# A change to a kernel

A Trainium2 kernel in raw Bass. Each change is traced through the code before it is run; then its result is given, and at the end why.

## The inputs

The reference program's inputs, by name, type and shape:

~~~text
L0_attn_x: float32 [2, 2048, 256]
L0_attn_Wq: float32 [256, 256]
L0_attn_bq: float32 [256]
L0_attn_Wk: float32 [256, 256]
L0_attn_bk: float32 [256]
L0_attn_Wv: float32 [256, 256]
L0_attn_bv: float32 [256]
L0_attn_Wo: float32 [256, 256]
L0_attn_bo: float32 [256]
L0_ffn_w_g: float32 [256, 8]
L0_ffn_c_fc: float32 [8, 256, 1024]
L0_ffn_c_proj: float32 [8, 1024, 256]
L0_c: float32 [2, 256]
L0_wmod: float32 [256, 1536]
~~~

## The kernel

This version passes the check below. Parts that the changes do not touch are left out, as marked.

~~~python
from contextlib import ExitStack
import numpy as np
import concourse.bass as bass
from concourse import mybir
B, T, D = 2, 2048, 256
N = B * T
H, DH = 16, 16
BH = B * H
NE, HID = 8, 1024
P = 128
TT = N // P
KC = D // P
CAP = int(2 * 1.25 * N / NE)
CAP += CAP % 2
SLOTS = NE * CAP
BLK = 256
NB = CAP // BLK
assert NB * BLK == CAP
TRASH = SLOTS + BLK
XROWS = TRASH + 2 * N
EPS = 1e-5
QT = 8
UQ = QT * P
NKT = T // P
VW = 32
KS = 6 * DH
PRO = 65
ROUTER_AT = 33000
PU = 33
def adaln_block(nc, x, wqk, bqk, wv, bv, wo, bo, wg, cfc, cproj, c, wmod, trig, consts, out):
    f32, bf16, i32, f32r = mybir.dt.float32, mybir.dt.bfloat16, mybir.dt.int32, mybir.dt.float32r
    ALU, ACT, AX = mybir.AluOpType, mybir.ActivationFunctionType, mybir.AxisListType
    qs = nc.dram_tensor("q_parts", [BH, 3 * DH, T], bf16, kind="Internal").ap()
    ks = nc.dram_tensor("k_parts", [BH, 3 * DH, T], bf16, kind="Internal").ap()
    os_ = nc.dram_tensor("o_heads", [BH, DH + 1, T], f32, kind="Internal").ap()
    linv = nc.dram_tensor("inv_sums", [BH, T], f32, kind="Internal").ap()
    xe = nc.dram_tensor("x_slots", [XROWS, D], f32, kind="Internal").ap()
    ye = nc.dram_tensor("y_slots", [SLOTS, D], f32, kind="Internal").ap()
    ctx = ExitStack()
    with ctx:
        def sb(name, shape, dt=f32, stack=ctx):
            return stack.enter_context(nc.sbuf_tensor(name, shape, dt))
        def sem(name):
            return ctx.enter_context(nc.semaphore(name))
# ... lines 45 to 51 left out
        GA, GB, CB, SB = range(4)
# ... lines 53 to 63 left out
        att = ExitStack()
        vall = sb("vall", [P, BH, NKT, DH + 1], stack=att)
        stk = sb("stk", [P, 4, T], bf16, att)
        qmx, kmx = stk[0:KS, 0:2, :], stk[0:KS, 2:4, :]
        qex = sb("qex", [KS + 3, 2, T], bf16, att)
        kex = sb("kex", [KS + 3, 2, T], bf16, att)
        vst = sb("vst", [P, 2, NKT, VW], stack=att)
        pr = sb("pr", [P, 4, UQ], stack=att)
        osb = sb("osb", [P, 2, 256], stack=att)
        zero = osb[:].rearrange("p a n -> p (a n)")
        mxp = sb("mxp", [P, 2, QT, 4], stack=att)
        nm = sb("nm", [P, 2, QT], stack=att)
        nmr = sb("nmr", [P, 2, 2, QT], stack=att)
        nil = sb("nil", [P, QT], stack=att)
        nmp = sb("nmp", [P, 2, 3, QT], bf16, att)
        nms = sb("nms", [3 * QT, 2, P], bf16, att)
# ... lines 80 to 101 left out
        ls = sb("ls", [P, 256], stack=epi)
        cxT = sb("cxT", [P, KC, T], stack=epi)
# ... lines 104 to 129 left out
        ps = ctx.enter_context(nc.psum_tensor("ps", [P, 8, 512], f32))
        bank = [ps[:, b, :] for b in range(8)]
        names = """c_in w_in x_in0 x_in1 x_in2 x_in3 zero_set zero_out v_one
            sil_exp sil_rep modc_mm bc_mm mod_done dch pch ach std_in std_out xn_done xT_mm hT_done
            qk_mm qk_used v_mm v_used r_done hi_done mid_in mid_done lo_in lo_done parts_out0 parts_out1 idb
            mxld0 mxld1 exld0 exld1 item mxfree nm_done nmp_done shift0 shift1
            vst_done st_mm p_done pv_mm o_done oout0 oout1
            bo_mm bo_done l_in l_rec l_out lb_in cx_pool cx_dve wo_mm x1_done xn2_done h2_dve h2_pool
            h2T_mm h2T_done lg_mm lg_out
            ex_in ex_done oh_done cum_mm idx_done slots_in wt_in wt_hi wt_done xr_in0 xr_in1 tx_mm xT_hi xT_sb
            fc_mm hh_done ht_done hl_done pj_mm y_done y_out0 y_out1 g_in0 g_in1 g_in2 g_in3 comb out_done""".split()
        S = {n: sem(n) for n in names}
        block = ctx.enter_context(nc.Block())
        def turned(i, u):
            if isinstance(i, int) and 4 * i + u == 0:
                return 33
            quiet = isinstance(i, int) and 4 * i + u == 2 * BH - 1
            return v1(i, 4 * PU, PRO + PU * (u - 1) + (1 if quiet else 11))
        def v1(i, a, c_):
            return i * a + c_
        NBODY = BH // 2
        SPLIT = NBODY // B
        TB = TT // B
        @block.sync
        def _(sp):
# ... lines 155 to 170 left out
            ZN = TRASH // P * D // 512
# ... lines 172 to 183 left out
            for par in range(2):
                sp.wait_ge(S[f"parts_out{par}"], 4 * 12 * 16)
            def load_stacks(qd, kd, par, head, sm):
                for dst, scr, q in ((qd, qs, True), (kd, ks, False)):
                    sp.dma_start(dst[0:48, par, :], scr[head, :, :]).then_inc(sm, 16)
                    src = scr[head, 0:32, :] if q else scr[head, 16:48, :]
                    sp.dma_start(dst[48:80, par, :], src).then_inc(sm, 16)
                    src = scr[head, 0:16, :] if q else scr[head, 32:48, :]
                    sp.dma_start(dst[80:96, par, :], src).then_inc(sm, 16)
            def shift(par, half, count):
                sp.wait_ge(S["mxfree"], count)
                dst = qex[KS:KS + 3, par, UQ * half:UQ * half + UQ].rearrange("r (t q) -> r t q", t=QT)
                sp.dma_start(dst, nms[:, half, :]).then_inc(S[f"shift{half}"], 16)
            load_stacks(qmx, kmx, 0, 0, S["mxld0"])
            load_stacks(qmx, kmx, 1, 1, S["mxld1"])
            load_stacks(qex, kex, 0, 0, S["exld0"])
            shift(0, 0, turned(0, 0))
            def body(i, last):
                for n in range(2):
                    head = i * 2 + n
                    final = last and n == 1
                    if not last:
                        sp.wait_ge(S["item"], v1(i, 4 * PU, PRO + 2 * PU * n))
                        load_stacks(qmx, kmx, n, i * 2 + (n + 2), S[f"mxld{n}"])
                    if not final:
                        if n or not isinstance(i, int):
                            sp.wait_ge(S["st_mm"], v1(i, 64, 32 * n))
                        load_stacks(qex, kex, 1 - n, i * 2 + (n + 1), S[f"exld{1 - n}"])
                    shift(n, 1, turned(i, 2 * n + 1))
                    for half in range(2):
                        if half == 1 and not final:
                            pass
                        sp.wait_ge(S["o_done"], v1(i, 4, 2 * n + half + 1))
                        for g in range(4):
                            q0 = UQ * half + 256 * g
                            sp.dma_start(os_[head, :, q0:q0 + 256],
                                         osb[32 * g:32 * g + DH + 1, half, :]).then_inc(S[f"oout{half}"], 16)
                        if half == 0 and not final:
                            shift(1 - n, 0, turned(i, 2 * n + 2))
            with sp.Fori(0, NBODY - 1) as i:
                body(i, False)
            body(NBODY - 1, True)
            sp.wait_ge(S["slots_in"], 2 * TT * 16)
            def load_rows_at(par, blk):
                sp.dma_start(xr[:, par], xe.rearrange("(g t p) d -> g p t d", p=P, t=2)[blk]) \
                    .then_inc(S[f"xr_in{par}"], 16)
            load_rows_at(0, 0)
            load_rows_at(1, 1)
            def moe_body(i, last):
                for e in range(2):
                    for b in range(NB):
                        n = e * NB + b
                        if not (last and n >= 2 * NB - 1):
                            sp.wait_ge(S["tx_mm"], v1(i, 2 * NB, n + 1))
                            load_rows_at(n % 2, i * (2 * NB) + (n + 2))
                        sp.wait_ge(S["y_done"], v1(i, 4 * NB, 2 * n + 2))
                        sp.dma_start(ye.rearrange("(g t p) d -> g p t d", p=P, t=2)[i * (2 * NB) + n],
                                     yb[:, n % 2]).then_inc(S[f"y_out{n % 2}"], 16)
# ... lines 242 to 251 left out
        def _(dve):
            V = nc.vector
            chain = [0]
            def link(ins):
                chain[0] += 1
                ins.then_inc(S["dch"], 1)
                dve.wait_ge(S["dch"], chain[0])
# ... lines 259 to 288 left out
            V.tensor_copy(rep[:, :, 0, :], bv_s[:].unsqueeze(2).broadcast_to([P, KC, P])).then_inc(S["bo_done"], 1)
            dve.wait_ge(S["bo_mm"], 1)
            link(V.tensor_tensor(bob[:], bank[5][:, 0:D], bob[:], ALU.add))
            def norm_std(k, n0, n1):
                V.tensor_scalar(std[:, n0:n1], mv[:, n0:n1, 1], EPS, None, ALU.add).then_inc(S["std_in"], 1)
                dve.wait_ge(S["std_out"], k)
                link(V.reciprocal(rstd[:, n0:n1], std[:, n0:n1]))
# ... lines 296 to 301 left out
            def normed(g):
                if g >= 2:
                    dve.wait_ge(S["xT_mm"], 2 * (g - 1))
                for t in range(4):
                    n = 4 * g + t
                    V.tensor_scalar(xn[:, g % 2, t, :], xs[:, n, :], mv[:, n, 0:1], rstd[:, n:n + 1],
                                    ALU.subtract, ALU.mult).then_inc(S["xn_done"], 1)
            normed(0)
            dve.wait_ge(S["w_in"], 128)
            for g in range(8):
# ... lines 312 to 318 left out
                for s in range(2):
# ... lines 320 to 327 left out
                    link(V.tensor_tensor(rq[:, g % 2, 2 * s + 1], tq[:, 2], tq[:, 3], ALU.add))
                    V.engine_nop().then_inc(S["r_done"], 1) if False else None
                V.memset(stats[:, 0, 0:1], 0.0).then_inc(S["r_done"], 1)
            def reduce_item(i, c_, q, kq, par, first_of_unit, units_before):
                dve.wait_ge(S["item"], v1(i, 4 * PU, c_ + 1))
                if first_of_unit and (units_before is not None):
                    dve.wait_ge(S["nm_done"], units_before)
                V.reduce_max(mxp[:, par, q, kq:kq + 1], bank[4 + c_ % 2], AX.X).then_inc(S["mxfree"], 1)
            def unit_max(i, c_, par, count):
                dve.wait_ge(S["mxfree"], v1(i, 4 * PU, c_ + 1))
                V.tensor_reduce(nm[:, par, :], mxp[:, par], AX.X, ALU.max, negate=True).then_inc(S["nm_done"], 1)
            for k in range(32):
                reduce_item(0, k, k // 4, k % 4, 0, False, None)
            unit_max(0, 31, 0, 0)
            dve.wait_ge(S["item"], 33)
            V.tensor_copy(nms[:, 0, :], bank[4].bitcast(bf16)[0:3 * QT, 0:P]).then_inc(S["mxfree"], 1)
            for k in range(32):
                reduce_item(0, 33 + k, k // 4, k % 4, 1, False, None)
            unit_max(0, 64, 1, 0)
            def att_body(i, last):
                for u in range(4):
                    base = PRO + PU * u
                    quiet = last and u >= 2
                    for k in range(32):
                        if k == 10 and not (last and u == 3):
                            c_ = base + (0 if quiet else 10)
                            dve.wait_ge(S["item"], v1(i, 4 * PU, c_ + 1))
                            par = (u + 1) % 2
                            src = bank[4 + c_ % 2].bitcast(bf16)[0:3 * QT, 0:P]
                            heads = (u + 1) // 2
                            dve.wait_ge(S[f"shift{par}"], v1(i, 32, 16 * heads)) \
                                if (heads or not isinstance(i, int)) else None
                            V.tensor_copy(nms[:, par, :], src).then_inc(S["mxfree"], 1)
                        if not quiet:
                            c_ = base + k + (k >= 10)
                            if k == 0:
                                dve.wait_ge(S["nm_done"], v1(i, 4, u + 1))
                            reduce_item(i, c_, k // 4, k % 4, u % 2, False, None)
                        if u == 1 and k == 16 and isinstance(i, int) and i == SPLIT:
                            inv_sums(0)
                    if not quiet:
                        dve.wait_ge(S["nmp_done"], v1(i, 4, u + 1))
                        unit_max(i, base + 32, u % 2, 0)
            def inv_sums(b):
                dve.wait_ge(S["l_in"], 16 * (b + 1))
                V.reciprocal(ls[:], ls[:]).then_inc(S["l_rec"], 1)
            def batch_end(b):
                for t in range(TB * b, TB * b + TB):
                    dve.wait_ge(S["wo_mm"], t + 1)
                    y = t2[:, t % 2]
                    link(V.tensor_tensor(y[:, 0, :], bank[4 + t % 2][:, 0:D], bob[:], ALU.add))
                    link(V.tensor_tensor(y[:, 1, :], y[:, 0, :], bc[:, GA, b], ALU.mult))
                    V.tensor_tensor(xs[:, t, :], xs[:, t, :], y[:, 1, :], ALU.add).then_inc(S["x1_done"], 1)
                    dve.wait_ge(S["x1_done"], t + 1)
                    link(V.bn_stats(stats[:, t, :], xs[:, t, :]))
                    link(V.bn_aggr(mv[:, t, :], stats[:, t, :]))
                norm_std(2 + b, TB * b, TB * b + TB)
                for t in range(TB * b, TB * b + TB):
                    y = t2[:, t % 2]
                    if t % 2 and t > 1:
                        dve.wait_ge(S["h2_pool"], t // 2)
                    V.tensor_scalar(y[:, 0, :], xs[:, t, :], mv[:, t, 0:1], rstd[:, t:t + 1],
                                    ALU.subtract, ALU.mult).then_inc(S["xn2_done"], 1)
                    if t % 2 == 0:
                        dve.wait_ge(S["xn2_done"], t + 1)
                        link(V.tensor_tensor(y[:, 1, :], y[:, 0, :], bc[:, CB, b], ALU.mult))
                        V.tensor_tensor(h2[:, t, :], y[:, 1, :], bc[:, SB, b], ALU.add).then_inc(S["h2_dve"], 1)
                dve.wait_ge(S["lg_mm"], TB * b + TB)
                V.tensor_copy(lg[:, TB * b:TB * b + TB, :],
                              bank[6][:, 0:TB * NE].rearrange("p (t e) -> p t e", e=NE)).then_inc(S["lg_out"], 1)
# ... lines 398 to 406 left out
            V.tensor_tensor(cxT[:, 0, :], cxT[:, 0, :], lT[:, 0, :], ALU.mult).then_inc(S["cx_dve"], 1)
# ... lines 408 to 412 left out
            def over_e(a):
                return a.unsqueeze(2).broadcast_to([P, TT, NE])
            def over_t(a):
                return a.unsqueeze(1).broadcast_to([P, TT, NE])
            def pick(k, src):
                link(V.tensor_reduce(m12[:, k, :], src, AX.X, ALU.max))
                link(V.tensor_tensor(lw2[:], src, over_e(m12[:, k, :]), ALU.is_equal))
                link(V.tensor_tensor(lw2[:], lw2[:], over_t(iota_m8), ALU.mult))
                link(V.tensor_reduce(rk[:, 0, k, :], lw2[:], AX.X, ALU.min))
                link(V.tensor_tensor(oh[:, k], over_t(iota_m8), over_e(rk[:, 0, k, :]), ALU.is_equal))
# ... lines 423 to 464 left out
            def low_parts(i, n):
                for hf in range(2):
                    dve.wait_ge(S["ht_done"], v1(i, 4 * NB, 2 * n + hf + 1))
                    V.tensor_tensor(hdp[1][:, n % 2, 4 * hf:4 * hf + 4, :], hd[:, hf],
                                    hdp[0][:, n % 2, 4 * hf:4 * hf + 4, :].bitcast(f32), ALU.subtract) \
                        .then_inc(S["hl_done"], 1)
            def xt_out(i, n):
                dve.wait_ge(S["tx_mm"], v1(i, 2 * NB, n + 1))
                if not (isinstance(i, int) and i * 2 * NB + n < 2):
                    dve.wait_ge(S["fc_mm"], v1(i, 4 * NB, 2 * (n - 1)))
                src = bank[6 + n % 2].rearrange("p (k s) -> p k s", k=KC)
                V.tensor_copy(xTp[0][:, n % 2], src).then_inc(S["xT_hi"], 1)
                dve.wait_ge(S["xT_hi"], v1(i, 2 * NB, n + 1))
                V.tensor_tensor(xTp[1][:, n % 2], src, xTp[0][:, n % 2].bitcast(f32), ALU.subtract) \
                    .then_inc(S["xT_sb"], 1)
            def y_out(i, n):
                for t in range(2):
                    dve.wait_ge(S["pj_mm"], v1(i, 4 * NB, 2 * n + t + 1))
                    if t == 0 and not (isinstance(i, int) and i * 2 * NB + n < 2):
                        dve.wait_ge(S[f"y_out{n % 2}"], v1(i, 16 * NB, 16 * (n // 2)))
                    V.tensor_copy(yb[:, n % 2, t, :], bank[4 + t][:, 0:D]).then_inc(S["y_done"], 1)
            xt_out(0, 0)
            def moe_body(i, last):
                for n in range(2 * NB):
                    low_parts(i, n)
                    if not (last and n == 2 * NB - 1):
                        xt_out(i, n + 1)
                    y_out(i, n)
# ... lines 493 to 505 left out
        def _(act):
            A = nc.scalar
# ... lines 508 to 511 left out
            for g in range(8 + 1):
                if g < 8:
                    b = g // 4
                    for k in range(KC):
                        act.wait_ge(S["xT_mm"], 2 * g + k + 1)
                        if g >= 2:
                            act.wait_ge(S["v_mm"], g - 1)
                        if g == 0:
                            act.wait_ge(S["mod_done"], 1)
                        A.activation(hT[:, g % 2, k, :], bank[k], ACT.Identity, scale=modc[:, 1, k, b:b + 1],
                                     bias=modc[:, 0, k, b:b + 1]).then_inc(S["hT_done"], 1)
                if g >= 1:
                    m = g - 1
                    act.wait_ge(S["v_mm"], m + 1)
                    b, k0 = m // 4, m % 4 * 4
                    if m == 0:
                        act.wait_ge(S["v_one"], 4)
                    for j in range(2):
                        src = bank[6 + j].rearrange("p (t h d) -> p t h d", t=2, h=H)
                        for t in range(2):
                            A.activation(vall[:, b * H:(b + 1) * H, k0 + 2 * j + t, 0:DH], src[:, t],
                                         ACT.Copy).then_inc(S["v_used"], 1)
                    act.wait_ge(S["r_done"], m + 1)
                    if m >= 2:
                        act.wait_ge(S[f"parts_out{m % 2}"], 12 * 16 * (m // 2))
                    if m == 0:
                        act.wait_ge(S["bc_mm"], 4)
                    A.activation(parts[:, m % 2, 0], rq[:, m % 2], ACT.Copy).then_inc(S["hi_done"], 1)
                    act.wait_ge(S["mid_in"], m + 1)
                    A.activation(parts[:, m % 2, 1], rq[:, m % 2], ACT.Copy).then_inc(S["mid_done"], 1)
                    act.wait_ge(S["lo_in"], m + 1)
                    A.activation(parts[:, m % 2, 2], rq[:, m % 2], ACT.Copy).then_inc(S["lo_done"], 1)
            def exp_step(i, c_):
                act.wait_ge(S["st_mm"], v1(i, 64, c_ + 1))
                if not (isinstance(i, int) and i == 0 and c_ < 4):
                    act.wait_ge(S["pv_mm"], v1(i, 64, c_ - 3))
                s = c_ % 2
                A.activation(pr[:, c_ % 4, :], ps[:, 2 * s:2 * s + 2, :].rearrange("p a n -> p (a n)"), ACT.Exp,
                             scale=0.25).then_inc(S["p_done"], 1)
            def att_body(i, last, split=False):
                for u in range(4):
                    for k in range(NKT):
                        if not ((last or split) and u == 3 and k >= NKT - 2):
                            exp_step(i, NKT * u + k + 2)
                    act.wait_ge(S["pv_mm"], v1(i, 64, NKT * (u + 1)))
                    if not (isinstance(i, int) and i == 0 and u < 2):
                        act.wait_ge(S[f"oout{u % 2}"], v1(i, 128, 64 * (u // 2)))
                    A.activation(osb[:, u % 2, :], bank[6 + u % 2][:, 0:256], ACT.Copy).then_inc(S["o_done"], 1)
            def batch_end(b):
                n0 = TB * b
                act.wait_ge(S["std_in"], 2 + b)
                A.activation(std[:, n0:n0 + TB], std[:, n0:n0 + TB], ACT.Sqrt).then_inc(S["std_out"], 1)
                for t in range(n0, n0 + TB):
                    act.wait_ge(S["h2T_mm"], t + 1)
                    if t >= 2:
                        act.wait_ge(S["lg_mm"], t - 1)
                    A.activation(h2T[:, t % 2], bank[4 + t % 2][:, 0:D].rearrange("p (k n) -> p k n", k=KC),
                                 ACT.Copy).then_inc(S["h2T_done"], 1)
            act.wait_ge(S["zero_out"], 16 * (TRASH // P * D // 512))
            exp_step(0, 0)
            exp_step(0, 1)
# ... lines 573 to 582 left out
            batch_end(1)
            act.wait_ge(S["ex_in"], 1)
            A.activation(lw[:], lw2[:], ACT.Exp).then_inc(S["ex_done"], 1)
            def gelu(i, n):
                for hf in range(2):
                    act.wait_ge(S["fc_mm"], v1(i, 4 * NB, 2 * n + hf + 1))
                    if hf == 0 and not (isinstance(i, int) and i * 2 * NB + n < 2):
                        act.wait_ge(S["pj_mm"], v1(i, 4 * NB, 2 * (n - 1)))
                    src = ps[:, 2 * hf:2 * hf + 2, :].rearrange("p a n -> p (a n)")
                    A.activation(hdp[0][:, n % 2, 4 * hf:4 * hf + 4, :].rearrange("p m s -> p (m s)"), src,
                                 ACT.Gelu).then_inc(S["hh_done"], 1)
                    if not (isinstance(i, int) and i * 2 * NB + n < 1):
                        act.wait_ge(S["hl_done"], v1(i, 4 * NB, 2 * (n - 1) + hf + 1))
                    act.wait_ge(S["hh_done"], v1(i, 4 * NB, 2 * n + hf + 1))
                    A.activation(hd[:, hf].rearrange("p m s -> p (m s)"), src, ACT.Gelu).then_inc(S["ht_done"], 1)
# ... lines 598 to 603 left out
        def _(pool):
            G = nc.gpsimd
            for g in range(8):
# ... lines 607 to 609 left out
                G.tensor_tensor(rq[:, g % 2], rq[:, g % 2], parts[:, g % 2, 1], ALU.subtract).then_inc(S["lo_in"], 1)
            def split_max(i, count, par):
                if not (isinstance(i, int) and i == 0 and count <= 2):
                    pool.wait_ge(S["mxfree"], turned(i, count - 3))
                pool.wait_ge(S["nm_done"], v1(i, 4, count))
                chn = lambda ins, k: (ins.then_inc(S["pch"], 1), pool.wait_ge(S["pch"], v1(i, 16, 4 * (count - 1) + k)))
                chn(G.tensor_tensor(nmp[:, par, 0], nm[:, par], nil[:], ALU.add), 1)
                chn(G.tensor_tensor(nmr[:, par, 0], nm[:, par], nmp[:, par, 0], ALU.subtract), 2)
                chn(G.tensor_tensor(nmp[:, par, 1], nmr[:, par, 0], nil[:], ALU.add), 3)
                chn(G.tensor_tensor(nmr[:, par, 1], nmr[:, par, 0], nmp[:, par, 1], ALU.subtract), 4)
                G.tensor_tensor(nmp[:, par, 2], nmr[:, par, 1], nil[:], ALU.add).then_inc(S["nmp_done"], 1)
            def stage_values(i, n, head):
                G.tensor_copy(vst[:, n, :, 0:DH + 1], vall[:, head]).then_inc(S["vst_done"], 1)
            pool.wait_ge(S["v_used"], 32)
            pool.wait_ge(S["v_one"], 4)
            stage_values(0, 0, 0)
            split_max(0, 1, 0)
            split_max(0, 2, 1)
            def att_body(i, last):
                for n in range(2):
                    if not (last and n == 1):
                        if not (isinstance(i, int) and i == 0 and n == 0):
                            pool.wait_ge(S["pv_mm"], v1(i, 64, 32 * n))
                        stage_values(i, 1 - n, i * 2 + (n + 1))
                    for half in range(2):
                        if not last or n == 0:
                            split_max(i, 2 * n + half + 3, half)
                        if isinstance(i, int) and i == SPLIT:
                            if n == 0 and half == 0:
                                load_sums(0)
                            elif n == 0:
                                load_outputs(0)
                            else:
                                normalise(0, n - 1 + half, range(4))
            def load_sums(b):
                for half in range(2):
                    pool.wait_ge(S[f"oout{half}"], (b + 1) * H * 4 * 16)
                pool.dma_start(ls[:], os_[b * H:(b + 1) * H, DH, :]).then_inc(S["l_in"], 16)
            def load_outputs(b):
                pool.wait_ge(S["l_rec"], b + 1)
                pool.dma_start(linv[b * H:(b + 1) * H, :], ls[:]).then_inc(S["l_out"], 16)
                pool.wait_ge(S["l_out"], 16 * (b + 1))
                if b:
                    pool.wait_ge(S["wo_mm"], TB * b)
                for k in range(KC):
                    h0 = b * H + 8 * k
                    pool.dma_start(cxT[:, k, :], os_[h0:h0 + 8, 0:DH, :]).then_inc(S["lb_in"], 16)
                    pool.dma_start(lT[:, k, :], linv[h0:h0 + 8, :].unsqueeze(1).broadcast_to([8, DH, T])) \
                        .then_inc(S["lb_in"], 16)
            def normalise(b, k, quarters):
                pool.wait_ge(S["lb_in"], 2 * 16 * KC * (b + 1))
                for q in quarters:
                    part = slice(512 * q, 512 * q + 512)
                    G.tensor_tensor(cxT[:, k, part], cxT[:, k, part], lT[:, k, part], ALU.mult) \
                        .then_inc(S["cx_pool"], 1)
            def batch_end(b):
                for t in range(TB * b + 1, TB * b + TB, 2):
                    pool.wait_ge(S["xn2_done"], t + 1)
                    y = t2[:, 1]
                    G.tensor_tensor(y[:, 1, :], y[:, 0, :], bc[:, CB, b], ALU.mult).then_inc(S["ach"], 1)
                    pool.wait_ge(S["ach"], t // 2 + 1)
                    G.tensor_tensor(h2[:, t, :], y[:, 1, :], bc[:, SB, b], ALU.add).then_inc(S["h2_pool"], 1)
            w1v = cfc.rearrange("e (k p) n -> e p k n", p=P)
            w2v = cproj.rearrange("e (k p) n -> e p k n", p=P)
            def load_weights(e):
                if e:
                    pool.wait_ge(S["wt_done"], 2 * e)
                pool.dma_start(stg[:, 0, :].rearrange("p (k n) -> p k n", k=KC), w1v[e]).then_inc(S["wt_in"], 16)
                pool.dma_start(stg[:, 1, :].rearrange("p (k n) -> p k n", n=D), w2v[e]).then_inc(S["wt_in"], 16)
            def split_weights(e):
                pool.wait_ge(S["wt_in"], 32 * (e + 1))
                if e >= 2:
                    pool.wait_ge(S["pj_mm"], 2 * NB * (e - 1))
                for j, w in enumerate((w1p, w2p)):
                    hi, lo = (w[c_][:, e % 2].rearrange("p k n -> p (k n)") for c_ in range(2))
                    G.tensor_copy(hi, stg[:, j, :]).then_inc(S["wt_hi"], 1)
                    pool.wait_ge(S["wt_hi"], 2 * e + j + 1)
                    G.tensor_tensor(lo, stg[:, j, :], hi.bitcast(f32), ALU.subtract).then_inc(S["wt_done"], 1)
            att_body(0, False)
            with pool.Fori(1, SPLIT) as i:
                att_body(i, False)
            att_body(SPLIT, False)
            batch_end(0)
            with pool.Fori(SPLIT + 1, NBODY - 1) as i:
                att_body(i, False)
            att_body(NBODY - 1, True)
            load_sums(1)
            load_outputs(1)
            normalise(1, 1, range(2, 4))
            pool.wait_ge(S["o_done"], 2 * BH)
            pool.wait_ge(S["lb_in"], 2 * 16 * KC * B)
            load_weights(0)
            batch_end(1)
# ... lines 703 to 714 left out
            for par in range(2):
                pool.wait_ge(S[f"y_out{par}"], NE * NB // 2 * 16)
            for t in range(TT):
                if t >= 4:
# ... lines 719 to 724 left out
        def _(pe):
            M = nc.tensor.matmul
# ... lines 727 to 735 left out
            for j, src in ((GA, 2), (GB, 5), (CB, 4), (SB, 3)):
# ... lines 737 to 740 left out
                m.then_inc(S["bc_mm"], 1)
            pe.wait_ge(S["bo_done"], 1)
            for k in range(KC):
                m = M(bank[5][:, 0:D], rep[:, k, 0, :], wo_s[:, k, :], start=(k == 0), stop=(k == KC - 1))
            m.then_inc(S["bo_mm"], 1)
            pe.wait_ge(S["mod_done"], 1)
            pe.wait_ge(S["w_in"], 128)
# ... lines 748 to 767 left out
                    for k in range(KC):
                        m = M(bank[6 + t // 2][:, D * (t % 2):D * (t % 2) + D], hT[:, g % 2, k, P * t:P * t + P],
                              wv_s[:, k, :], start=(k == 0), stop=(k == KC - 1))
                m.then_inc(S["v_mm"], 1)
            def score(i, par, item, q, kq, free):
                if free:
                    pe.wait_ge(S["mxfree"], v1(i, 4 * PU, item - 1))
                M(bank[4 + item % 2], qmx[:, par, P * q:P * q + P], kmx[:, par, 512 * kq:512 * kq + 512],
                  start=True, stop=True).then_inc(S["item"], 1)
            def turn(i, item, par, count):
                pe.wait_ge(S["nmp_done"], v1(i, 4, count))
                pe.wait_ge(S["mxfree"], v1(i, 4 * PU, item - 1))
                nc.tensor.transpose(bank[4 + item % 2].bitcast(bf16)[0:3 * QT, 0:P],
                                    nmp[:, par].rearrange("p c t -> p (c t)"), identb[:]).then_inc(S["item"], 1)
            def scoresT(i, c_):
                n, half, k = c_ // 32 % 2, c_ // NKT % 2, c_ % NKT
                if not (isinstance(i, int) and i == 0 and c_ < 2):
                    pe.wait_ge(S["p_done"], v1(i, 64, c_ - 1))
                s = c_ % 2
                for j in range(2):
                    q0 = UQ * half + 512 * j
                    m = M(bank[2 * s + j], kex[:, n, P * k:P * k + P], qex[:, n, q0:q0 + 512], start=True, stop=True)
                m.then_inc(S["st_mm"], 1)
            def unit_ready(i, c_):
                n, half = c_ // 32 % 2, c_ // NKT % 2
                if half == 0:
                    pe.wait_ge(S[f"exld{n}"], v1(i, 96, 96 * (c_ // 64 + 1)))
                pe.wait_ge(S[f"shift{half}"], v1(i, 32, 16 * (c_ // 32 + 1)))
            def weigh(i, c_):
                n, unit, k = c_ // 32 % 2, c_ // NKT % 2, c_ % NKT
                pe.wait_ge(S["p_done"], v1(i, 64, c_ + 1))
                if k == 0 and not (isinstance(i, int) and i == 0 and c_ < 32):
                    pe.wait_ge(S["o_done"], v1(i, 4, c_ // NKT - 1))
                if k == 0 and unit == 0:
                    pe.wait_ge(S["vst_done"], v1(i, 2, n + 1))
                for g in range(4):
                    m = M(bank[6 + unit][32 * g:32 * g + VW, 0:256], vst[:, n, k, :],
                          pr[:, c_ % 4, 256 * g:256 * g + 256], start=(k == 0), stop=(k == NKT - 1),
                          tile_position=(0, 32 * g))
                m.then_inc(S["pv_mm"], 1)
            pe.wait_ge(S["mxld0"], 96)
            pe.wait_ge(S["idb"], 1)
            pe.wait_ge(S["r_done"], 8)
            for k in range(32):
                score(0, 0, k, k // 4, k % 4, k >= 2)
            turn(0, 32, 0, 1)
            for k in range(32):
                score(0, 0, 33 + k, QT + k // 4, k % 4, True)
            unit_ready(0, 0)
            pe.wait_ge(S["v_one"], 4)
            pe.wait_ge(S["v_used"], 32)
            scoresT(0, 0)
            def att_body(i, last):
                for u in range(4):
                    n, half = u // 2, u % 2
                    quiet = last and u >= 2
                    base = PRO + PU * u
                    for k in range(NKT):
                        c_ = NKT * u + k
                        if not (last and c_ == 63):
                            if k == NKT - 1:
                                unit_ready(i, c_ + 1)
                            scoresT(i, c_ + 1)
                        if not quiet:
                            if k == 0 and half == 0:
                                pe.wait_ge(S[f"mxld{1 - n}"], v1(i, 96, 96 * (n + 1)))
                            m = 2 * k
                            score(i, 1 - n, base + m + (m >= 10), QT * half + m // 4, m % 4, True)
                        weigh(i, c_)
                        if not quiet:
                            m = 2 * k + 1
                            score(i, 1 - n, base + m + (m >= 10), QT * half + m // 4, m % 4, True)
                        if k == 4 and not (last and u == 3):
                            turn(i, base + (0 if quiet else 10), (u + 1) % 2, u + 2)
            def logits(t):
                pe.wait_ge(S["h2T_done"], t + 1)
                for k in range(KC):
                    m = M(bank[6][:, NE * (t % TB):NE * (t % TB) + NE], h2T[:, t % 2, k, :], wg_s[:, k, :],
                          start=(k == 0), stop=(k == KC - 1))
                m.then_inc(S["lg_mm"], 1)
            def batch_end(b):
                n0 = TB * b
                items = PRO + PU * 4 * (SPLIT + 1) if b == 0 else PRO + PU * (2 * BH - 2) + 1
                pe.wait_ge(S["mxfree"], items)
                pe.wait_ge(S["o_done"], 4 * SPLIT + 3 if b == 0 else 2 * BH - 1)
                pe.wait_ge(S["cx_pool"], 8 + 2 * b)
                if b:
                    pe.wait_ge(S["cx_dve"], 2)
                for t in range(n0, n0 + TB):
                    if t >= n0 + 2:
                        pe.wait_ge(S["x1_done"], t - 1)
                    for k in range(KC):
                        m = M(bank[4 + t % 2][:, 0:D], cxT[:, k, P * (t - n0):P * (t - n0) + P], wo_s[:, k, :],
                              start=(k == 0), stop=(k == KC - 1))
                    m.then_inc(S["wo_mm"], 1)
                for t in range(n0, n0 + TB):
                    pe.wait_ge(S["h2_pool" if t % 2 else "h2_dve"], t // 2 + 1)
                    pe.wait_ge(*((S["h2T_done"], t - 1) if t >= n0 + 2 else (S["x1_done"], n0 + TB)))
                    for k in range(KC):
                        m = nc.tensor.transpose(bank[4 + t % 2][:, P * k:P * k + P], h2[:, t, P * k:P * k + P],
                                                ident)
                    m.then_inc(S["h2T_mm"], 1)
                    if t > n0:
                        logits(t - 1)
                logits(n0 + TB - 1)
                pe.wait_ge(S["lg_out"], b + 1)
# ... lines 874 to 883 left out
            ohf = oh[:].rearrange("p k t e -> p (k t e)")
            M(bank[5], tri, ohf, start=True, stop=True).then_inc(S["cum_mm"], 1)
            M(bank[6], onesm[:], ohf, start=True, stop=True).then_inc(S["cum_mm"], 1)
            def turn_rows(i, n):
                pe.wait_ge(S[f"xr_in{n % 2}"], v1(i, 16 * NB, 16 * (n // 2 + 1)))
                if not (isinstance(i, int) and i * 2 * NB + n < 2):
                    pe.wait_ge(S["xT_sb"], v1(i, 2 * NB, n - 1))
                for k in range(KC):
                    for t in range(2):
                        m = nc.tensor.transpose(bank[6 + n % 2][:, BLK * k + P * t:BLK * k + P * t + P],
                                                xr[:, n % 2, t, P * k:P * k + P], ident)
                m.then_inc(S["tx_mm"], 1)
            pe.wait_ge(S["idx_done"], 1)
            turn_rows(0, 0)
            PAIRS = ((0, 0), (0, 1), (1, 0))
# ... lines 899 to 935 left out
_ORDER = ["x", "wqk", "bqk", "wv", "bv", "wo", "bo", "wg", "cfc", "cproj", "c", "wmod", "trig", "consts"]
def kernel(L0_attn_x, L0_attn_Wq, L0_attn_bq, L0_attn_Wk, L0_attn_bk, L0_attn_Wv, L0_attn_bv, L0_attn_Wo,
# ... lines 938 to 945 left out
    ang = np.tile((np.arange(T, dtype=np.float32)[:, None] * inv[None]).T, (H, 1))
# ... lines 947 to 963 left out
    args = [nc.dram_tensor(k, arrays[k].shape, mybir.dt.from_np(arrays[k].dtype), kind="ExternalInput").ap()
            for k in _ORDER]
    out = nc.dram_tensor("out", (B, T, D), mybir.dt.float32, kind="ExternalOutput").ap()
# ... lines 967 to 970 left out
~~~

## The check

Each version is built for the chip and then run in the instruction-level simulator with its race detector on. The run must end, and the outputs must be finite and agree with the reference within bounds. A version can fail by a data race, a semaphore race, a deadlock, NaN or inf, wrong values, a read of memory that it has not written, or a refusal by the build. The simulator fills memory that was never written with NaN and refuses most reads of bytes that still belong to an earlier tile.

## Change 1, to the kernel above

~~~diff
--- before.py
+++ after.py
@@ -32,7 +32,7 @@
     ALU, ACT, AX = mybir.AluOpType, mybir.ActivationFunctionType, mybir.AxisListType
     qs = nc.dram_tensor("q_parts", [BH, 3 * DH, T], bf16, kind="Internal").ap()
     ks = nc.dram_tensor("k_parts", [BH, 3 * DH, T], bf16, kind="Internal").ap()
-    os_ = nc.dram_tensor("o_heads", [BH, DH + 1, T], f32, kind="Internal").ap()
+    os_ = nc.dram_tensor("o_heads", [2, BH, DH + 1, T], f32, kind="Internal").ap()
     linv = nc.dram_tensor("inv_sums", [BH, T], f32, kind="Internal").ap()
     xe = nc.dram_tensor("x_slots", [XROWS, D], f32, kind="Internal").ap()
     ye = nc.dram_tensor("y_slots", [SLOTS, D], f32, kind="Internal").ap()
@@ -69,8 +69,8 @@
         kex = sb("kex", [KS + 3, 2, T], bf16, att)
         vst = sb("vst", [P, 2, NKT, VW], stack=att)
         pr = sb("pr", [P, 4, UQ], stack=att)
-        osb = sb("osb", [P, 2, 256], stack=att)
-        zero = osb[:].rearrange("p a n -> p (a n)")
+        osb = sb("osb", [P, 512], stack=att)
+        zero = osb[:]
         mxp = sb("mxp", [P, 2, QT, 4], stack=att)
         nm = sb("nm", [P, 2, QT], stack=att)
         nmr = sb("nmr", [P, 2, 2, QT], stack=att)
@@ -134,7 +134,7 @@
             qk_mm qk_used v_mm v_used r_done hi_done mid_in mid_done lo_in lo_done parts_out0 parts_out1 idb
             mxld0 mxld1 exld0 exld1 item mxfree nm_done nmp_done shift0 shift1
             vst_done st_mm p_done pv_mm o_done oout0 oout1
-            bo_mm bo_done l_in l_rec l_out lb_in cx_pool cx_dve wo_mm x1_done xn2_done h2_dve h2_pool
+            bo_mm bo_done l_in l_rec l_out lb_in cx_in cx_pool cx_dve wo_mm x1_done xn2_done h2_dve h2_pool
             h2T_mm h2T_done lg_mm lg_out
             ex_in ex_done oh_done cum_mm idx_done slots_in wt_in wt_hi wt_done xr_in0 xr_in1 tx_mm xT_hi xT_sb
             fc_mm hh_done ht_done hl_done pj_mm y_done y_out0 y_out1 g_in0 g_in1 g_in2 g_in3 comb out_done""".split()
@@ -211,13 +211,11 @@
                         load_stacks(qex, kex, 1 - n, i * 2 + (n + 1), S[f"exld{1 - n}"])
                     shift(n, 1, turned(i, 2 * n + 1))
                     for half in range(2):
-                        if half == 1 and not final:
-                            pass
                         sp.wait_ge(S["o_done"], v1(i, 4, 2 * n + half + 1))
                         for g in range(4):
-                            q0 = UQ * half + 256 * g
-                            sp.dma_start(os_[head, :, q0:q0 + 256],
-                                         osb[32 * g:32 * g + DH + 1, half, :]).then_inc(S[f"oout{half}"], 16)
+                            q0 = UQ * half + 512 * (g % 2)
+                            sp.dma_start(os_[g // 2, head, :, q0:q0 + 512],
+                                         osb[32 * g:32 * g + DH + 1, :]).then_inc(S[f"oout{half}"], 16)
                         if half == 0 and not final:
                             shift(1 - n, 0, turned(i, 2 * n + 2))
             with sp.Fori(0, NBODY - 1) as i:
@@ -332,7 +330,7 @@
                 dve.wait_ge(S["item"], v1(i, 4 * PU, c_ + 1))
                 if first_of_unit and (units_before is not None):
                     dve.wait_ge(S["nm_done"], units_before)
-                V.reduce_max(mxp[:, par, q, kq:kq + 1], bank[4 + c_ % 2], AX.X).then_inc(S["mxfree"], 1)
+                V.reduce_max(mxp[:, par, q, kq:kq + 1], bank[4 + c_ % 3], AX.X).then_inc(S["mxfree"], 1)
             def unit_max(i, c_, par, count):
                 dve.wait_ge(S["mxfree"], v1(i, 4 * PU, c_ + 1))
                 V.tensor_reduce(nm[:, par, :], mxp[:, par], AX.X, ALU.max, negate=True).then_inc(S["nm_done"], 1)
@@ -340,20 +338,23 @@
                 reduce_item(0, k, k // 4, k % 4, 0, False, None)
             unit_max(0, 31, 0, 0)
             dve.wait_ge(S["item"], 33)
-            V.tensor_copy(nms[:, 0, :], bank[4].bitcast(bf16)[0:3 * QT, 0:P]).then_inc(S["mxfree"], 1)
+            V.tensor_copy(nms[:, 0, :], bank[4 + 32 % 3].bitcast(bf16)[0:3 * QT, 0:P]).then_inc(S["mxfree"], 1)
             for k in range(32):
                 reduce_item(0, 33 + k, k // 4, k % 4, 1, False, None)
-            unit_max(0, 64, 1, 0)
             def att_body(i, last):
                 for u in range(4):
                     base = PRO + PU * u
                     quiet = last and u >= 2
                     for k in range(32):
+                        if k == 3 and not (last and u == 3):
+                            if not (isinstance(i, int) and i == 0 and u == 0):
+                                dve.wait_ge(S["nmp_done"], v1(i, 4, u))
+                            unit_max(i, base - 1, (u + 1) % 2, 0)
                         if k == 10 and not (last and u == 3):
                             c_ = base + (0 if quiet else 10)
                             dve.wait_ge(S["item"], v1(i, 4 * PU, c_ + 1))
                             par = (u + 1) % 2
-                            src = bank[4 + c_ % 2].bitcast(bf16)[0:3 * QT, 0:P]
+                            src = bank[4 + c_ % 3].bitcast(bf16)[0:3 * QT, 0:P]
                             heads = (u + 1) // 2
                             dve.wait_ge(S[f"shift{par}"], v1(i, 32, 16 * heads)) \
                                 if (heads or not isinstance(i, int)) else None
@@ -365,11 +366,8 @@
                             reduce_item(i, c_, k // 4, k % 4, u % 2, False, None)
                         if u == 1 and k == 16 and isinstance(i, int) and i == SPLIT:
                             inv_sums(0)
-                    if not quiet:
-                        dve.wait_ge(S["nmp_done"], v1(i, 4, u + 1))
-                        unit_max(i, base + 32, u % 2, 0)
             def inv_sums(b):
-                dve.wait_ge(S["l_in"], 16 * (b + 1))
+                dve.wait_ge(S["l_in"], 32 * (b + 1))
                 V.reciprocal(ls[:], ls[:]).then_inc(S["l_rec"], 1)
             def batch_end(b):
                 for t in range(TB * b, TB * b + TB):
@@ -544,7 +542,7 @@
             def exp_step(i, c_):
                 act.wait_ge(S["st_mm"], v1(i, 64, c_ + 1))
                 if not (isinstance(i, int) and i == 0 and c_ < 4):
-                    act.wait_ge(S["pv_mm"], v1(i, 64, c_ - 3))
+                    act.wait_ge(S["pv_mm"], v1(i, 32, c_ // 2 - 1))
                 s = c_ % 2
                 A.activation(pr[:, c_ % 4, :], ps[:, 2 * s:2 * s + 2, :].rearrange("p a n -> p (a n)"), ACT.Exp,
                              scale=0.25).then_inc(S["p_done"], 1)
@@ -553,10 +551,10 @@
                     for k in range(NKT):
                         if not ((last or split) and u == 3 and k >= NKT - 2):
                             exp_step(i, NKT * u + k + 2)
-                    act.wait_ge(S["pv_mm"], v1(i, 64, NKT * (u + 1)))
-                    if not (isinstance(i, int) and i == 0 and u < 2):
-                        act.wait_ge(S[f"oout{u % 2}"], v1(i, 128, 64 * (u // 2)))
-                    A.activation(osb[:, u % 2, :], bank[6 + u % 2][:, 0:256], ACT.Copy).then_inc(S["o_done"], 1)
+                    act.wait_ge(S["pv_mm"], v1(i, 32, NKT // 2 * (u + 1)))
+                    if not (isinstance(i, int) and i == 0 and u == 0):
+                        act.wait_ge(S[f"oout{(u + 1) % 2}"], v1(i, 128, 64 * ((u + 1) // 2)))
+                    A.activation(osb[:], bank[7], ACT.Copy).then_inc(S["o_done"], 1)
             def batch_end(b):
                 n0 = TB * b
                 act.wait_ge(S["std_in"], 2 + b)
@@ -629,7 +627,7 @@
                 for n in range(2):
                     if not (last and n == 1):
                         if not (isinstance(i, int) and i == 0 and n == 0):
-                            pool.wait_ge(S["pv_mm"], v1(i, 64, 32 * n))
+                            pool.wait_ge(S["pv_mm"], v1(i, 32, 16 * n))
                         stage_values(i, 1 - n, i * 2 + (n + 1))
                     for half in range(2):
                         if not last or n == 0:
@@ -644,7 +642,11 @@
             def load_sums(b):
                 for half in range(2):
                     pool.wait_ge(S[f"oout{half}"], (b + 1) * H * 4 * 16)
-                pool.dma_start(ls[:], os_[b * H:(b + 1) * H, DH, :]).then_inc(S["l_in"], 16)
+                for half in range(2):
+                    if half:
+                        pool.wait_ge(S["l_in"], 32 * b + 16)
+                    pool.dma_start(ls[:], os_[half, b * H:(b + 1) * H, DH, :],
+                                   accum_op=ALU.add if half else ALU.bypass).then_inc(S["l_in"], 16)
             def load_outputs(b):
                 pool.wait_ge(S["l_rec"], b + 1)
                 pool.dma_start(linv[b * H:(b + 1) * H, :], ls[:]).then_inc(S["l_out"], 16)
@@ -653,7 +655,11 @@
                     pool.wait_ge(S["wo_mm"], TB * b)
                 for k in range(KC):
                     h0 = b * H + 8 * k
-                    pool.dma_start(cxT[:, k, :], os_[h0:h0 + 8, 0:DH, :]).then_inc(S["lb_in"], 16)
+                    pool.dma_start(cxT[:, k, :], os_[0, h0:h0 + 8, 0:DH, :]).then_inc(S["cx_in"], 16)
+                pool.wait_ge(S["cx_in"], 16 * KC * (2 * b + 1))
+                for k in range(KC):
+                    h0 = b * H + 8 * k
+                    pool.dma_start(cxT[:, k, :], os_[1, h0:h0 + 8, 0:DH, :], accum_op=ALU.add).then_inc(S["lb_in"], 16)
                     pool.dma_start(lT[:, k, :], linv[h0:h0 + 8, :].unsqueeze(1).broadcast_to([8, DH, T])) \
                         .then_inc(S["lb_in"], 16)
             def normalise(b, k, quarters):
@@ -771,13 +777,13 @@
                 m.then_inc(S["v_mm"], 1)
             def score(i, par, item, q, kq, free):
                 if free:
-                    pe.wait_ge(S["mxfree"], v1(i, 4 * PU, item - 1))
-                M(bank[4 + item % 2], qmx[:, par, P * q:P * q + P], kmx[:, par, 512 * kq:512 * kq + 512],
+                    pe.wait_ge(S["mxfree"], v1(i, 4 * PU, item - 2))
+                M(bank[4 + item % 3], qmx[:, par, P * q:P * q + P], kmx[:, par, 512 * kq:512 * kq + 512],
                   start=True, stop=True).then_inc(S["item"], 1)
             def turn(i, item, par, count):
                 pe.wait_ge(S["nmp_done"], v1(i, 4, count))
-                pe.wait_ge(S["mxfree"], v1(i, 4 * PU, item - 1))
-                nc.tensor.transpose(bank[4 + item % 2].bitcast(bf16)[0:3 * QT, 0:P],
+                pe.wait_ge(S["mxfree"], v1(i, 4 * PU, item - 2))
+                nc.tensor.transpose(bank[4 + item % 3].bitcast(bf16)[0:3 * QT, 0:P],
                                     nmp[:, par].rearrange("p c t -> p (c t)"), identb[:]).then_inc(S["item"], 1)
             def scoresT(i, c_):
                 n, half, k = c_ // 32 % 2, c_ // NKT % 2, c_ % NKT
@@ -794,22 +800,22 @@
                     pe.wait_ge(S[f"exld{n}"], v1(i, 96, 96 * (c_ // 64 + 1)))
                 pe.wait_ge(S[f"shift{half}"], v1(i, 32, 16 * (c_ // 32 + 1)))
             def weigh(i, c_):
-                n, unit, k = c_ // 32 % 2, c_ // NKT % 2, c_ % NKT
-                pe.wait_ge(S["p_done"], v1(i, 64, c_ + 1))
-                if k == 0 and not (isinstance(i, int) and i == 0 and c_ < 32):
-                    pe.wait_ge(S["o_done"], v1(i, 4, c_ // NKT - 1))
-                if k == 0 and unit == 0:
+                n, unit, k = c_ // 32 % 2, c_ // NKT, c_ % NKT
+                pe.wait_ge(S["p_done"], v1(i, 64, c_ + 2))
+                if k == 0 and not (isinstance(i, int) and i == 0 and unit == 0):
+                    pe.wait_ge(S["o_done"], v1(i, 4, unit))
+                if k == 0 and unit % 2 == 0:
                     pe.wait_ge(S["vst_done"], v1(i, 2, n + 1))
                 for g in range(4):
-                    m = M(bank[6 + unit][32 * g:32 * g + VW, 0:256], vst[:, n, k, :],
-                          pr[:, c_ % 4, 256 * g:256 * g + 256], start=(k == 0), stop=(k == NKT - 1),
-                          tile_position=(0, 32 * g))
+                    odd, q0 = g // 2, 512 * (g % 2)
+                    m = M(bank[7][32 * g:32 * g + VW, :], vst[:, n, k + odd, :], pr[:, (c_ + odd) % 4, q0:q0 + 512],
+                          start=(k == 0), stop=(k == NKT - 2), tile_position=(0, 32 * g))
                 m.then_inc(S["pv_mm"], 1)
             pe.wait_ge(S["mxld0"], 96)
             pe.wait_ge(S["idb"], 1)
             pe.wait_ge(S["r_done"], 8)
             for k in range(32):
-                score(0, 0, k, k // 4, k % 4, k >= 2)
+                score(0, 0, k, k // 4, k % 4, k >= 3)
             turn(0, 32, 0, 1)
             for k in range(32):
                 score(0, 0, 33 + k, QT + k // 4, k % 4, True)
@@ -817,28 +823,33 @@
             pe.wait_ge(S["v_one"], 4)
             pe.wait_ge(S["v_used"], 32)
             scoresT(0, 0)
+            scoresT(0, 1)
             def att_body(i, last):
                 for u in range(4):
                     n, half = u // 2, u % 2
                     quiet = last and u >= 2
                     base = PRO + PU * u
-                    for k in range(NKT):
+                    for k in range(0, NKT, 2):
                         c_ = NKT * u + k
-                        if not (last and c_ == 63):
-                            if k == NKT - 1:
-                                unit_ready(i, c_ + 1)
-                            scoresT(i, c_ + 1)
-                        if not quiet:
-                            if k == 0 and half == 0:
-                                pe.wait_ge(S[f"mxld{1 - n}"], v1(i, 96, 96 * (n + 1)))
-                            m = 2 * k
-                            score(i, 1 - n, base + m + (m >= 10), QT * half + m // 4, m % 4, True)
-                        weigh(i, c_)
-                        if not quiet:
-                            m = 2 * k + 1
-                            score(i, 1 - n, base + m + (m >= 10), QT * half + m // 4, m % 4, True)
+                        def maxima(m):
+                            if not quiet:
+                                score(i, 1 - n, base + m + (m >= 10), QT * half + m // 4, m % 4, True)
+                        if not quiet and k == 0 and half == 0:
+                            pe.wait_ge(S[f"mxld{1 - n}"], v1(i, 96, 96 * (n + 1)))
+                        more = not (last and c_ == 62)
+                        if more:
+                            if k == NKT - 2:
+                                unit_ready(i, c_ + 2)
+                            scoresT(i, c_ + 2)
+                        maxima(2 * k)
+                        maxima(2 * k + 1)
                         if k == 4 and not (last and u == 3):
                             turn(i, base + (0 if quiet else 10), (u + 1) % 2, u + 2)
+                        if more:
+                            scoresT(i, c_ + 3)
+                        maxima(2 * k + 2)
+                        weigh(i, c_)
+                        maxima(2 * k + 3)
             def logits(t):
                 pe.wait_ge(S["h2T_done"], t + 1)
                 for k in range(KC):
@@ -849,7 +860,6 @@
                 n0 = TB * b
                 items = PRO + PU * 4 * (SPLIT + 1) if b == 0 else PRO + PU * (2 * BH - 2) + 1
                 pe.wait_ge(S["mxfree"], items)
-                pe.wait_ge(S["o_done"], 4 * SPLIT + 3 if b == 0 else 2 * BH - 1)
                 pe.wait_ge(S["cx_pool"], 8 + 2 * b)
                 if b:
                     pe.wait_ge(S["cx_dve"], 2)
~~~

### Trace

1. Hunks in order.
 - `os_` gains a leading dimension of 2.
 - `osb` becomes one `[P, 512]` buffer, and `zero` follows it.
 - New semaphore `cx_in`.
 - SP stores 512 columns per group into `os_[g // 2]`.
 - DVE: maxima rotate over banks 4, 5, 6 (`c_ % 3`). `unit_max` moves from the end of a unit to `k == 3` of the next, and leaves the prologue for unit 1. `l_in` target becomes 32 per batch.
 - ACT: `pv_mm` counted per pair; output copied from bank 7 to all of `osb`.
 - Pool: `pv_mm` halved; `load_sums` and `load_outputs` load part 0, then accumulate part 1, with `cx_in` between.
 - PE: `mxfree` target is `item - 2`; two `scoresT` ahead; `weigh` handles two chunks into bank 7; the `o_done` wait in `batch_end` goes.

2. Bank rotation. Item n reuses the bank of item n-3, whose reduce makes `mxfree` n-2. That is `item - 2`. Across trips 4 * PU = 132, a multiple of 3, so `(base + m) % 3` with the trip left out names the same bank. Item 3 waits for 1; item 65 waits for 63. PE and DVE both use `% 3`, so this agrees.

3. First use of bank 6 as a maxima bank: item 2, not free-waited, issued before `pe.wait_ge(S["v_used"], 32)`. Could ACT still be reading bank 6 for the last value group? PE first waits `mxld0` 96, whose loads follow SP's `parts_out` waits. The last parts copies on ACT (`lo_done`) come after the value copies, and the Trainium skill gives ScalarE a strict FIFO queue. The lines tying the parts stores to `lo_done` are left out, so this order is plausible rather than shown.

4. Pair counts. A unit has 16 chunks, hence 8 `pv_mm` and 32 per body. `exp_step` c overwrites `pr[c % 4]`, last read in pair c//2-2, so count c//2-1 is needed; the line waits exactly that. `weigh(c)` reads chunks c and c+1, and waits `p_done` c+2. At c = 14: `scoresT(17)` waits `p_done` 16, which ACT reaches after exp 15; exp 17 waits `pv_mm` 7, the pairs up to chunk 13. No cycle there.

5. Bank 7 and `osb`. `weigh` at k = 0 waits `o_done` 4i+unit, the previous unit's copy. ACT at u = 1 waits `oout0` 64, at u = 2 `oout1` 64, at u = 3 `oout0` 128, at u = 0 of trip i `oout1` 128i. Each is the preceding unit's four stores. The output is 512 fp32, one bank, and the groups lie in four different quadrants, so each `start` clears only its own quadrant's bits.

6. `load_sums`. Part 0 adds 16, the wait is 32b+16, part 1 adds 16, and DVE waits 32(b+1). Batch 0: 16, then 32. Batch 1: 48, then 64. Consistent. The accumulating DMAs are issued by GpSimd, which the Trainium skill requires for accumulation, and each waits for its base load.

7. `load_outputs`, with KC = 2. Increments of `cx_in` come only from
 `pool.dma_start(cxT[:, k, :], os_[0, h0:h0 + 8, 0:DH, :]).then_inc(S["cx_in"], 16)`,
 two per call, so 32 per batch. The accumulating loads increment `lb_in`, not `cx_in`. The wait is `16 * KC * (2 * b + 1)`. For b = 0 it is 32 and is met. For b = 1 it is 32 * 3 = 96, while two calls give 64 in all. The name is new in this diff, so unchanged unseen lines hold no further increment. Could another call supply the rest? The printed Pool code calls `load_outputs(0)` at SPLIT and `load_outputs(1)` once. Pool therefore stays at 96 for ever; `lb_in` for batch 1 never comes, `normalise(1, ...)` never runs, and PE's `cx_pool` wait of 10 in `batch_end(1)` is never met.

8. `lb_in` itself: two accumulates and two `lT` loads give 64 per batch, matching `2 * 16 * KC * (b + 1)`. The slip is in the new count alone.

9. The delayed `unit_max`. The first is in the prologue; the one in (i, u) makes `nm_done` 4i+u+2. Buffer reuse: it writes `nm` last read by split 4i+u, and waits `nmp_done` 4i+u. The middle of an ordinary trip is fine: `turn` at u needs `nmp_done` 4i+u+2, its maximum is made at `k == 3`, and PE has issued items up to m = 9 by then. In the last body u = 0, 1, 2 run it, totalling 1 + 60 + 3 = 64, as many as the 64 turns.

10. The SPLIT trip, B * H = 32 heads, NBODY = 16, SPLIT = 8. Pool at n = 1, half = 1 runs `split_max(8, 6, 1)`, which waits `nm_done` 38, and only afterwards `normalise(0, 1, range(4))`. Who makes 38? 4i+u+2 = 38 gives i = 9, u = 0, `k == 3`: the body after SPLIT. Previously it was made at the end of body 8.

11. PE `batch_end(0)` waits `cx_pool` 8, that is both `normalise(0, 0, ...)` and `normalise(0, 1, ...)`. DVE `batch_end(0)` waits `wo_mm`, which follows that. If DVE runs `batch_end(0)` between bodies 8 and 9, as Pool's printed sequence does, then DVE waits on PE, PE on Pool, and Pool on DVE's body 9. DVE's own calls are left out, so this cycle is very likely rather than fully shown. It would come before the stop of step 7.

12. The removed `o_done` wait in `batch_end`: banks 4 to 6 are covered by the `mxfree` total, and bank 7 is not touched by the printed epilogue lines. Bank 6 logits follow the `mxfree` count too, so nothing is lost.

13. Weighing. Step 7 is certain on every schedule if the run gets that far: 96 asked, 64 given. Step 10 probably halts the run earlier, at the first batch's end. Both are waits that nothing can meet. The only competing doubt, the bank 6 order of step 3, is likely ordered by the parts chain. The forecast is a hang.

Verdict before the run: it deadlocks (chance of passing: 2 in 100).

### Result

The version deadlocked.

~~~text
DeadlockException: Deadlock detected!
simulate(): machine quiescent with 60 timeline(s) still parked — deadlock:
  core 0 I-2105: parked on SemWait { wait: SyncWait { sync_type: semaphore, id: 161, ant_name: Some("wo_mm"), wait_mode: sem_ge_imm, wait_value: Some(1), wait_reg: None }, receive_overhead_ns: 7 }
  core 0 I-293: parked on SemWait { wait: SyncWait { sync_type: semaphore, id: 140, ant_name: Some("mxfree"), wait_mode: sem_ge_reg, wait_value: None, wait_reg: Some("SP_tmp_290") }, receive_overhead_ns: 0 }
  core 0 I-5136: parked on SemWait { wait: SyncWait { sync_type: semaphore, id: 117, ant_name: Some("std_in"), wait_mode: sem_ge_imm, wait_value: Some(2), wait_reg: None }, receive_overhead_ns: 8 }
  core 0 I-6415: parked on SemWait { wait: SyncWait { sync_type: semaphore, id: 141, ant_name: Some("nm_done"), wait_mode: sem_ge_imm, wait_value: Some(38), wait_reg: None }, receive_overhead_ns: 35 }
[cut]
~~~

## Why change 1 failed

Another version passed the same check. Against the failing version:

~~~diff
--- before.py
+++ after.py
@@ -630,7 +630,7 @@
                             pool.wait_ge(S["pv_mm"], v1(i, 32, 16 * n))
                         stage_values(i, 1 - n, i * 2 + (n + 1))
                     for half in range(2):
-                        if not last or n == 0:
+                        if (not last or n == 0) and not (isinstance(i, int) and i == SPLIT and n + half == 2):
                             split_max(i, 2 * n + half + 3, half)
                         if isinstance(i, int) and i == SPLIT:
                             if n == 0 and half == 0:
@@ -656,7 +656,7 @@
                 for k in range(KC):
                     h0 = b * H + 8 * k
                     pool.dma_start(cxT[:, k, :], os_[0, h0:h0 + 8, 0:DH, :]).then_inc(S["cx_in"], 16)
-                pool.wait_ge(S["cx_in"], 16 * KC * (2 * b + 1))
+                pool.wait_ge(S["cx_in"], 16 * KC * (b + 1))
                 for k in range(KC):
                     h0 = b * H + 8 * k
                     pool.dma_start(cxT[:, k, :], os_[1, h0:h0 + 8, 0:DH, :], accum_op=ALU.add).then_inc(S["lb_in"], 16)
@@ -696,6 +696,7 @@
                 att_body(i, False)
             att_body(SPLIT, False)
             batch_end(0)
+            split_max(SPLIT, 6, 1)
             with pool.Fori(SPLIT + 1, NBODY - 1) as i:
                 att_body(i, False)
             att_body(NBODY - 1, True)
~~~

The message has a Pool-style wait, `nm_done` at 38, parked with DVE's likely wait for `wo_mm` 1 and ACT's likely `std_in` 2. `split_max(i, 2 * n + half + 3, half)` at i = SPLIT = 8, n = half = 1 is count 6, and `v1(8, 4, 6)` is 38. After the change `unit_max` runs at `k == 3` of the next unit. The one in body i, unit u makes count 4i+u+2, so 38 is made at i = 9, u = 0.

DVE reaches body 9 only after `batch_end(0)`, which waits `wo_mm` 1. PE issues that after `cx_pool` 8, and the second four of those come from `normalise(0, 1, range(4))`, which Pool runs after the blocked `split_max`. That closes the cycle.

Before the change the same line was safe: unit 3 of body 8 ended with a `unit_max` that made 38.

The repair skips that call in the SPLIT body and issues `split_max(SPLIT, 6, 1)` after Pool's `batch_end(0)`. This cures the cycle: the call now follows the normalising. The rule comes from the code: each engine's queue is in order, and no increment can arrive. The waits are the kernel's own, so a chip would hang too (not run).

The other hunk, `16 * KC * (b + 1)`, removes the second fault: 96 asked, 64 given.

The trace in hindsight. The forecast was right, and step 10 decided it, with step 11 naming the cycle; `nm_done` 38 in the message is its number. Recounted: 4i+u+2 = 38 gives i = 9, u = 0; `cx_pool` 4+4 = 8; `cx_in` 16 * 2 * 3 = 96 against 64; 1 + 60 + 3 = 64 maxima; 132 = 3 * 44. No step on the path to the hang is false; step 12's remark on bank 7 holds for the `batch_end` lines alone, since the printed `turn_rows` later writes bank 7 through `bank[6 + n % 2]`.

Step 11 rested on left-out DVE calls; `wo_mm` 1 parked beside `nm_done` 38 settles it. Step 7 is a true second fault that this run never reached (not run); the passing version does not have it. Step 3's order rested on left-out lines; the passing version was not reported for a race there.

To carry over. When a change moves a producer's step from the end of one loop unit into the next, check every special trip where another engine's in-order queue still waits for that step before supplying the work that lets the producer reach the next unit. Also multiply out a new semaphore's target for each call, not the first alone.
